# A change to a kernel

A Trainium2 kernel in raw Bass. Each change is traced through the code before it is run; then its result is given, and at the end why.

## The inputs

The reference program's inputs, by name, type and shape:

~~~text
L0_attn_x: float32 [4, 512, 256]
L0_attn_Wq: float32 [256, 256]
L0_attn_Wk: float32 [256, 16]
L0_attn_Wv: float32 [256, 16]
L0_attn_Wo: float32 [256, 256]
L0_ffn_gate_w: float32 [8, 256]
L0_ffn_gate_bias: float32 [8]
L0_ffn_shared_gw: float32 [704, 256]
L0_ffn_shared_dw: float32 [256, 352]
L0_ffn_up_w: float32 [8, 352, 256]
L0_ffn_down_w: float32 [8, 256, 176]
L1_attn_in_proj_w: float32 [1280, 256]
L1_attn_dt_in_proj_w: float32 [128, 256]
L1_attn_dt_proj_w: float32 [512, 128]
L1_attn_dt_proj_b: float32 [512]
L1_attn_conv_w: float32 [512, 4]
L1_attn_conv_b: float32 [512]
L1_attn_A_log: float32 [512, 16]
L1_attn_D: float32 [512]
L1_attn_out_proj_w: float32 [256, 512]
L1_ffn_gate_w: float32 [64, 256]
L1_ffn_gu_w: float32 [64, 128, 256]
L1_ffn_dp_w: float32 [64, 256, 64]
L1_ffn_sh_gate_w: float32 [64, 256]
L1_ffn_sh_up_w: float32 [64, 256]
L1_ffn_sh_down_w: float32 [256, 64]
L1_ffn_sh_gate1_w: float32 [1, 256]
~~~

## The kernel

This version passes the check below. Parts that the changes do not touch are left out, as marked.

~~~python
from contextlib import ExitStack
import concourse.bass as bass
from concourse import mybir
P = 128
ALU = mybir.AluOpType
ACT = mybir.ActivationFunctionType
AX = mybir.AxisListType
F32 = mybir.dt.float32
F32R = mybir.dt.float32r
BF16 = mybir.dt.bfloat16
U32 = mybir.dt.uint32
NEG = -1.0e30
TAKEN = -3.0e38
RING = 2
WSLOTS = 4
LEAD = 2
DECAYS = 4
def split_rows(tile, rows, expert_rows, experts):
    lo, hi = tile * P, tile * P + P
    cut = next((e * expert_rows for e in range(1, experts + 1) if lo < e * expert_rows < hi), lo + 64)
    return [(0, cut - lo, min(lo // expert_rows, experts)), (cut - lo, P, min(cut // expert_rows, experts))]
def macaron_kernel(nc, a, out):
    NBATCH, SEQ, C = a["L0_attn_x"].shape
    KT = C // P
    NT = SEQ // P
    T = NBATCH * SEQ
    EPS = 1e-5
    HEADS = C // a["L0_attn_Wk"].shape[1]
    HD = a["L0_attn_Wk"].shape[1]
    SCALE = float(HD) ** -0.5
    HPT = P // HD
    E0, G0ROWS, _ = a["L0_ffn_up_w"].shape
    H0 = G0ROWS // 2
    HS = a["L0_ffn_shared_dw"].shape[1]
# ... lines 35 to 39 left out
    PAIRS = E1 // 2
    TILES1 = PAIRS + 1
    R0, R1 = E0 + 1, E1 + 1
    DI, NST = a["L1_attn_A_log"].shape
    DXB = 128
    XH = DXB // NST
    REP = DI // DXB
    JT = DI // P
    OZ, OX, OB, OC = 0, DI, 2 * DI, 2 * DI + DXB
    WIN = OC + DI
    TAPS = a["L1_attn_conv_w"].shape[1]
    REC = 2 * KT * P + C
    assert (SEQ, C, KT, NT, HD, NST, JT, REP, H1, TOP0) == (512, 256, 2, 4, 16, 16, 4, 4, 64, 2)
    with ExitStack() as ctx:
        def sb(name, shape, dt=F32):
            return ctx.enter_context(nc.sbuf_tensor(name, shape, dt))
        def sem(name):
            return ctx.enter_context(nc.semaphore(name))
        wrec0 = nc.dram_tensor("wrec0", (TILES0, P, 2 * REC), F32, kind="Internal").ap()
        wrec1 = nc.dram_tensor("wrec1", (TILES1, P, 2 * REC), F32, kind="Internal").ap()
        route_t = nc.dram_tensor("route_t", (R1, T), F32, kind="Internal").ap()
# ... lines 61 to 109 left out
        XPAD = SEQ + TAPS - 1
        ARENA = RING * XPAD + (NBATCH * KT + 6 * RING + DECAYS + 3) * SEQ
        arena = sb("arena", [P, ARENA])
        wts = [sq[:, c, 1, :] for c in range(RING)]
        def region(at, *dims):
            n = 1
            for d in dims:
                n *= d
            names = "abcd"[:len(dims)]
            v = arena[:, at:at + n]
            if len(dims) > 1:
                v = v.rearrange(f"p ({' '.join(names)}) -> p {' '.join(names)}",
                                **{k: d for k, d in zip(names[1:], dims[1:])})
            return v, at + n
# ... lines 124 to 149 left out
        xact, o = region(o, RING, SEQ)
        dt, o = region(o, RING, SEQ)
        sp_e, o = region(o, SEQ)
        sp_1, o = region(o, SEQ)
# ... lines 154 to 166 left out
        ps = ctx.enter_context(nc.psum_tensor("ps", [P, 8, SEQ], F32))
        x_loaded = sem("x_loaded")
        w_loaded = sem("w_loaded")
        small_loaded = sem("small_loaded")
        consts = sem("consts")
        m_turned = sem("m_turned")
        small_ready = sem("small_ready")
        padded = sem("padded")
        attn_out = sem("attn_out")
        out_turned = sem("out_turned")
        m_kept = sem("m_kept")
        a_ready = sem("a_ready")
        stage_loaded = [sem(f"stage_loaded{i}") for i in range(WSLOTS)]
        rec_turned = sem("rec_turned")
        rec_hi = sem("rec_hi")
        rec_lo = sem("rec_lo")
        rec_stored = [sem(f"rec_stored{i}") for i in range(WSLOTS)]
        e_loaded = [sem(f"e_loaded{i}") for i in range(WSLOTS)]
        e_stored = [sem(f"e_stored{i}") for i in range(WSLOTS)]
        e_turned = sem("e_turned")
        e_hi = sem("e_hi")
        e_lo = sem("e_lo")
        mean_ready = sem("mean_ready")
        centred = sem("centred")
        squared = sem("squared")
        var_ready = sem("var_ready")
        log_done = sem("log_done")
        rstd_ready = sem("rstd_ready")
        xn_ready = sem("xn_ready")
        xn_hi = sem("xn_hi")
        xn_lo = sem("xn_lo")
        logits_ready = sem("logits_ready")
        route_dve = sem("route_dve")
        route_exp = sem("route_exp")
        route_ready = sem("route_ready")
        route_turned = sem("route_turned")
        route_kept = sem("route_kept")
        route_stored = sem("route_stored")
        wrec_in = [sem(f"wrec_in{i}") for i in range(WSLOTS)]
        wbc_in = [sem(f"wbc_in{i}") for i in range(RING)]
        gate_ready = sem("gate_ready")
        up_ready = sem("up_ready")
        silu_done = sem("silu_done")
        prod_done = sem("prod_done")
        weighted = sem("weighted")
        hid_hi = sem("hid_hi")
        hid_lo = sem("hid_lo")
        down_done = sem("down_done")
        x_updated = sem("x_updated")
        xn_copied = sem("xn_copied")
        qkv_ready = sem("qkv_ready")
        q_kept = sem("q_kept")
        k_kept = sem("k_kept")
        v_kept = sem("v_kept")
        score_ready = sem("score_ready")
        max_found = sem("max_found")
        negmax = sem("negmax")
        prob_ready = sem("prob_ready")
        prob_turned = sem("prob_turned")
        probT_kept = sem("probT_kept")
        pv_done = sem("pv_done")
        inv_ready = sem("inv_ready")
        o_normed = sem("o_normed")
        o_turned = sem("o_turned")
        o_kept = sem("o_kept")
        b_ready = sem("b_ready")
        b_hi = sem("b_hi")
        b_lo = sem("b_lo")
        dt_in_ready = sem("dt_in_ready")
        dt_in_kept = sem("dt_in_kept")
        bq_in = [sem(f"bq_in{j}") for j in range(JT)]
        proj_ready = sem("proj_ready")
        proj_taken = sem("proj_taken")
        diagonals = sem("diagonals")
        dt_abs = sem("dt_abs")
        dt_exp = sem("dt_exp")
        dt_one = sem("dt_one")
        dt_lost = sem("dt_lost")
        dt_log = sem("dt_log")
        dt_sum = sem("dt_sum")
        dt_done = sem("dt_done")
        dtx_done = sem("dtx_done")
        skip_set = sem("skip_set")
        c_lo = sem("c_lo")
        b_spread = sem("b_spread")
        c_spread = sem("c_spread")
        decay_ready = sem("decay_ready")
        bx_done = sem("bx_done")
        scanned = sem("scanned")
        hc_done = sem("hc_done")
        y_added = sem("y_added")
        y_gated = sem("y_gated")
        y_out = sem("y_out")
        stored = sem("stored")
        past_sp, past_pool, past_pe, past_dve = (sem(f"past_{e}") for e in ("sp", "pool", "pe", "dve"))
        out_kept = sem("out_kept")
        block = ctx.enter_context(nc.Block())
        F0A, ATT, F0B, F1A, SSM, F1B = range(6)
        ROUTED = {F0A: 0, F0B: 1, F1A: 2, F1B: 3}
        TILES = {F0A: TILES0, F0B: TILES0, F1A: TILES1, F1B: TILES1}
        FFNS = [F0A, F0B, F1A, F1B]
        PAIRS_OF = NBATCH // 2
        NCONST = 24
        D0 = 18
        D1 = 15
        def tiles_before(layer, pr):
            return sum(PAIRS_OF * TILES[f] for f in FFNS if f < layer) + pr * TILES[layer]
        def slot_uses(layer, s):
            return len([t for t in range(TILES[layer]) if t % WSLOTS == s])
        def slot_count(layer, pr, s):
            return sum(PAIRS_OF * slot_uses(f, s) for f in FFNS if f < layer) + pr * slot_uses(layer, s)
        def ring_uses(layer, s):
            return len([t for t in range(TILES[layer]) if t % RING == s])
        def ring_count(layer, pr, s):
            return sum(PAIRS_OF * ring_uses(f, s) for f in FFNS if f < layer) + pr * ring_uses(layer, s)
        def dve_route_before(layer, chunk):
            n = 0
            for f in FFNS:
                if f < layer:
                    n = n + NBATCH * (D0 if f in (F0A, F0B) else D1)
            return n + chunk * (D0 if layer in (F0A, F0B) else D1)
        def ROUTED_EXP(layer, chunk):
            return ROUTED[layer] * NBATCH + chunk
        def x_before(layer):
            return KT * NBATCH * layer + (KT * (NBATCH * (JT - 1) + 1) if layer > SSM else 0)
        JOBS = 5
        PROJ_BANK = (4, 5, 4, 5, 4)
        PARTS = (1, KT, TAPS, KT, KT)
        JOB_NAMES = ("dt", "x", "conv", "C", "z")
        PE_AT = {"dt": 0, "x": 1, "put": 3, "conv": 5, "C": 10, "z": 13}
        ACT_AT = {"skip": 2, "dt": 3, "x": 5, "log": 7, "conv": 12, "C": 12, "z": 14}
        POOL_AT = {"dtx": 13}
        DVE_AT = {"add": 5, "one": 6, "sum": 8, "done": 9, "C": 12}
        STEPS = JT * NST
        NPREP = TILES0 + 1
        EPB = PAIRS // NBATCH
        def weight_pieces(g):
            if g == TILES0:
                return [(0, H1, a["L1_ffn_sh_gate_w"], a["L1_ffn_sh_up_w"], a["L1_ffn_sh_down_w"])]
            found, r, end = [], g * P, min(g * P + P, ROWS0)
            up, down = a["L0_ffn_up_w"], a["L0_ffn_down_w"]
            shared, sdown = a["L0_ffn_shared_gw"], a["L0_ffn_shared_dw"]
            while r < end:
                e = min(r // H0, E0)
                i = r - e * H0
                m = min((H0 if e < E0 else HS) - i, end - r)
                if e < E0:
                    w = up[e, i:i + m, :], up[e, H0 + i:H0 + i + m, :], down[e, :, i:i + m]
                else:
                    w = shared[HS + i:HS + i + m, :], shared[i:i + m, :], sdown[:, i:i + m]
                found.append((r - g * P, r - g * P + m, *w))
                r += m
            return found
        def padding(g):
            return {TILES0 - 1: ROWS0 - P * (TILES0 - 1), NPREP - 1: H1}.get(g, P)
        def stage_count(g):
            return 48 * sum(len(weight_pieces(x)) for x in range(g % WSLOTS, g + 1, WSLOTS))
        @block.sync
        def _(sp):
            xr = a["L0_attn_x"].rearrange("b (t p) c -> p (b t) c", p=P)
            sp.dma_start(xnat[:, :].rearrange("p (t c) -> p t c", c=C), xr[:, 0:8, :]).then_inc(x_loaded, 16)
            sp.dma_start(xnat2[:, :].rearrange("p (t c) -> p t c", c=C), xr[:, 8:16, :]).then_inc(x_loaded, 16)
            sp.dma_start(st_in, a["L1_attn_in_proj_w"].rearrange("(r p) c -> p r c", p=P)).then_inc(w_loaded, 16)
            sp.dma_start(st_dtin, a["L1_attn_dt_in_proj_w"]).then_inc(w_loaded, 16)
            sp.dma_start(st_dt, a["L1_attn_dt_proj_w"].rearrange("(j p) c -> p j c", p=P)).then_inc(w_loaded, 16)
            sp.dma_start(st_out, a["L1_attn_out_proj_w"].rearrange("(k p) c -> p k c", p=P)).then_inc(w_loaded, 16)
            sp.dma_start(st_g0[0:E0, :], a["L0_ffn_gate_w"]).then_inc(w_loaded, 16)
            sp.dma_start(st_g1[0:E1, :], a["L1_ffn_gate_w"]).then_inc(w_loaded, 16)
            sp.dma_start(st_g1[E1:R1, :], a["L1_ffn_sh_gate1_w"]).then_inc(w_loaded, 16)
            def store_record(g):
                sp.wait_ge(rec_lo, g + 1 + RING)
                dst = wrec0[g] if g < TILES0 else wrec1[PAIRS]
                sp.dma_start(dst, wslot[:, g % WSLOTS, :, :].rearrange("p h w -> p (h w)").bitcast(F32)
                             ).then_inc(rec_stored[g % WSLOTS], 16)
            for g in range(NPREP):
                s = g % WSLOTS
                if g >= WSLOTS:
                    sp.wait_ge(rec_turned, g - WSLOTS + 1)
                for first, end, gate, up, down in weight_pieces(g):
                    dst = stage[:, s, 2, :].rearrange("p (k r) -> p k r", k=KT)[:, :, first:end]
                    sp.dma_start(stage[first:end, s, 0, :], gate).then_inc(stage_loaded[s], 16)
                    sp.dma_start(stage[first:end, s, 1, :], up).then_inc(stage_loaded[s], 16)
                    sp.dma_start(dst, down.rearrange("(k p) r -> p k r", p=P)).then_inc(stage_loaded[s], 16)
                if g >= WSLOTS:
                    store_record(g - WSLOTS)
            for g in range(NPREP - WSLOTS, NPREP):
                store_record(g)
            for s in range(WSLOTS):
                sp.wait_ge(rec_stored[s], 16 * len(range(s, NPREP, WSLOTS)))
            sp.sem_inc(route_stored, 16 * RING)
            for s in range(WSLOTS):
                sp.sem_inc(e_stored[s], 16)
            def route_out(layer, c, chunk, routed):
                sp.wait_ge(route_kept, routed + 1)
                sp.sem_inc(past_sp, 1)
                rows = R0 if layer in (F0A, F0B) else R1
                sp.dma_start(route_t.rearrange("r (b s) -> r b s", s=SEQ)[0:rows, chunk, :],
                             wts[c][0:rows, :]).then_inc(route_stored, 16)
            def load_record(layer, t, s, g):
                src = wrec0 if layer in (F0A, F0B) else wrec1
                sp.wait_ge(down_done, 2 * (g - WSLOTS + 1) + RING)
                sp.sem_inc(past_sp, 1)
                sp.dma_start(wslot[:, s, :, :].rearrange("p h w -> p (h w)").bitcast(F32), src[bass.ds(t, 1), :, :].rearrange("t p w -> (t p) w")).then_inc(wrec_in[s], 16)
            def load_routing(pr, r, g, pieces):
                sp.wait_ge(weighted, 2 * (g - RING + 1) + RING)
                sp.sem_inc(past_sp, 1)
                for lo, hi, row in pieces:
                    src = route_t.rearrange("r (q s) -> r q s", s=SEQ)[bass.ds(row, 1), bass.ds(2 * pr, 2), :]
                    sp.dma_start(wbc[lo:hi, r, :, :], src.broadcast_to([hi - lo, 2, SEQ])).then_inc(wbc_in[r], 16)
            def ffn(layer):
                n = TILES[layer]
                with sp.Fori(0, PAIRS_OF) as pr:
                    base = tiles_before(layer, pr)
                    sp.wait_ge(down_done, 2 * base + RING)
                    sp.sem_inc(past_sp, 1)
                    for t in range(WSLOTS):
                        src = wrec0 if layer in (F0A, F0B) else wrec1
                        sp.dma_start(wslot[:, t, :, :].rearrange("p h w -> p (h w)").bitcast(F32), src[t]).then_inc(wrec_in[t], 16)
                    for c in range(2):
                        route_out(layer, c, 2 * pr + c, ROUTED[layer] * NBATCH + 2 * pr + c)
                    sp.wait_ge(route_stored, 16 * (ROUTED[layer] * NBATCH + 2 * pr) + 32 + 16 * RING)
                    sp.sem_inc(past_sp, 1)
                    if layer in (F0A, F0B):
                        for t in range(n):
                            load_routing(pr, t % RING, base + t, split_rows(t, ROWS0, H0, E0))
                            if WSLOTS <= t + LEAD < n:
                                load_record(layer, t + LEAD, (t + LEAD) % WSLOTS, base + t + LEAD)
                    else:
                        rows = [(2 * t, 2 * t + 1) if t < PAIRS else (E1, E1) for t in range(n)]
                        first, turns = WSLOTS - LEAD, PAIRS // WSLOTS - 1
                        for t in range(first):
                            load_routing(pr, t % RING, base + t, [(0, H1, rows[t][0]), (H1, P, rows[t][1])])
                        with sp.Fori(0, turns) as i:
                            for u in range(WSLOTS):
                                t = WSLOTS * i + first + u
                                load_routing(pr, (first + u) % RING, base + t, [(0, H1, 2 * t), (H1, P, 2 * t + 1)])
                                load_record(layer, t + LEAD, u, base + t + LEAD)
                        for t in range(WSLOTS * turns + first, n):
                            load_routing(pr, t % RING, base + t, [(0, H1, rows[t][0]), (H1, P, rows[t][1])])
                            if t + LEAD < n:
                                load_record(layer, t + LEAD, (t + LEAD) % WSLOTS, base + t + LEAD)
            def expert_records():
                gu, dp = a["L1_ffn_gu_w"], a["L1_ffn_dp_w"]
                sp.wait_ge(xn_ready, KT * NBATCH * (ATT + 1))
                with sp.Fori(0, PAIRS // WSLOTS) as h:
                    for u in range(WSLOTS):
                        E = WSLOTS * h + u
                        sp.wait_ge(e_turned, E + 1)
                        sp.sem_inc(past_sp, 1)
                        for q in range(2):
                            e = bass.ds(2 * E + q, 1)
                            rows = slice(q * H1, q * H1 + H1)
                            sp.dma_start(estage[u][rows, 0, :], gu[e, 0:H1, :].rearrange("e i c -> (e i) c")).then_inc(e_loaded[u], 16)
                            sp.dma_start(estage[u][rows, 1, :], gu[e, H1:2 * H1, :].rearrange("e i c -> (e i) c")).then_inc(e_loaded[u], 16)
                            sp.dma_start(estage[u][:, 2, :].rearrange("p (k r) -> p k r", k=KT)[:, :, rows],
                                         dp[e, :, :].rearrange("e (k p) r -> p (e k) r", p=P)).then_inc(e_loaded[u], 16)
                    for u in range(WSLOTS):
                        E = WSLOTS * h + u
                        sp.wait_ge(e_lo, E + 2)
                        sp.sem_inc(past_sp, 1)
                        sp.dma_start(wrec1[bass.ds(E, 1), :, :].rearrange("t p w -> (t p) w"),
# ... lines 428 to 431 left out
                def move_b(b, j):
                    rows = slice(2 * NST * j, 2 * NST * (j + 1))
                    sp.dma_start(bqh[:, j, :].bitcast(F32), bh_all[rows, b, :].bitcast(F32)).then_inc(bq_in[j], 16)
                    sp.dma_start(bql[:, j, :].bitcast(F32), bl_all[rows, b, :].bitcast(F32)).then_inc(bq_in[j], 16)
# ... lines 436 to 488 left out
        TURNED = turned_groups()
        NX = NBATCH * KT
        def turned_after(g):
            per = -(-len(TURNED) // NPREP)
            return list(enumerate(TURNED))[per * g:per * g + per]
        UNITS = []
# ... lines 495 to 498 left out
        NU = len(UNITS)
        PER_PAIR = NU // EPB
        @block.gpsimd
        def _(pool):
            done = [0]
            def link(ins):
                done[0] += 1
                ins.then_inc(consts, 1)
                pool.wait_ge(consts, done[0])
# ... lines 508 to 549 left out
            def weigh(q, c, r):
                pool.wait_ge(prod_done, q + 1 + RING)
                pool.wait_ge(hid_lo, q + 1)
                pool.tensor_tensor(iw[:, c, :], prod[:, c, :], wbc[:, r, c, :], ALU.mult).then_inc(weighted, 1)
            def tile(layer, pr, t, r, nth, base):
                pool.wait_ge(wbc_in[r], 32 * (ring_count(layer, pr, r) + nth + 1))
                for c in range(2):
                    weigh(2 * (base + t) + c, c, r)
            def ffn(layer):
                n = TILES[layer]
                with pool.Fori(0, PAIRS_OF) as pr:
                    base = tiles_before(layer, pr)
                    with pool.Fori(0, n // RING) as i:
                        for u in range(RING):
                            tile(layer, pr, RING * i + u, u, i, base)
                    for t in range(n // RING * RING, n):
                        tile(layer, pr, t, t % RING, t // RING, base)
            def ssm():
                def times_x(N, r):
                    pool.wait_ge(proj_taken, JOBS * N + 3 + RING)
                    pool.wait_ge(dt_done, N + 1)
                    pool.tensor_tensor(dtx[:, r, :], dt[:, r, :], xact[:, r, :], ALU.mult).then_inc(dtx_done, 1)
                times_x(0, 0)
                with pool.Fori(0, NBATCH) as b:
# ... lines 574 to 585 left out
            def attention():
                pool.wait_ge(xn_ready, KT * NBATCH * (ATT + 1))
                pool.tensor_copy(xn[:, 0, :, :], xns[:, 0, :, :]).then_inc(xn_copied, 1)
                with pool.Fori(0, NBATCH - 1) as b:
                    pool.wait_ge(qkv_ready, 4 * b + 4)
                    pool.sem_inc(past_pool, 1)
                    pool.tensor_copy(xn[:, 0, :, :], xns[:, b + 1, :, :]).then_inc(xn_copied, 1)
# ... lines 593 to 599 left out
        def _(pe):
# ... lines 601 to 629 left out
            def product(bank, pairs, start=True, stop=True):
                for n, (w, v) in enumerate(pairs):
                    last = pe.matmul(bank, w, v, start=start and n == 0, stop=stop and n == len(pairs) - 1)
                return last
            def normalise(layer, b, c, x_count):
                R = layer * NBATCH + b
                pe.wait_ge(x_updated, x_count + 1)
                product(ps[:, 4 + c, :], [(ones[:], xT[:, k, b, :]) for k in range(KT)]).then_inc(mean_ready, 1)
                return R
            def variance(R, c):
                pe.wait_ge(squared, R + 1)
                product(ps[:, 6 + c, :], [(ones[:], sq[:, c, k, :]) for k in range(KT)]).then_inc(var_ready, 1)
            def normalise_all(layer):
                for b in range(0, NBATCH, 2):
                    if b:
                        pe.wait_ge(centred, KT * (layer * NBATCH + b))
                    Rs = [normalise(layer, b + c, c, x_before(layer)) for c in range(2)]
                    if b:
                        pe.wait_ge(log_done, layer * NBATCH + b)
                    for c in range(2):
                        variance(Rs[c], c)
            def route(layer, R, c, routed):
                gw, E = (gw0, E0) if layer in (F0A, F0B) else (gw1, R1)
                pe.wait_ge(xn_ready, KT * (R + 1))
                for i in range(NT):
                    last = product(ps[:, 2 + c, i * E:i * E + E],
                                   [(xn[:, c, k, i * P:i * P + P], gw[:, k, :]) for k in range(KT)])
                last.then_inc(logits_ready, 1)
            def route_turn(layer, c, routed):
                rows = R0 if layer in (F0A, F0B) else R1
                pe.wait_ge(route_ready, routed + 2)
                for i in range(NT):
                    last = pe.transpose(ps[0:rows, c, i * P:i * P + P], wr[:, i, 0:rows], ident[:])
                last.then_inc(route_turned, 1)
            def gate_up(q, c, s):
                pe.wait_ge(silu_done, q + 1)
                for w, bank, free, ready in ((0, 4 + c, silu_done, gate_ready), (1, 6 + c, prod_done, up_ready)):
                    if w:
                        pe.wait_ge(prod_done, q + 1)
                    pairs = []
                    for k in range(KT):
                        at = slice((2 * k + w) * P, (2 * k + w + 1) * P)
                        pairs += [(wslot[:, s, 0, at], xnh[:, c, k, :]), (wslot[:, s, 0, at], xnl[:, c, k, :]),
                                  (wslot[:, s, 1, at], xnh[:, c, k, :])]
                    product(ps[:, bank, :], pairs).then_inc(ready, 1)
            def down(q, c, s, start=False, stop=False):
                pe.wait_ge(hid_lo, q + 1 + RING)
                for k in range(KT):
                    at = slice(2 * KT * P + k * P, 2 * KT * P + k * P + P)
                    for n, (w, v) in enumerate(((wslot[:, s, 0, at], iwh[:, c, :]), (wslot[:, s, 0, at], iwl[:, c, :]),
                                                (wslot[:, s, 1, at], iwh[:, c, :]))):
                        last = pe.matmul(ps[:, 2 * c + k, :], w, v, start=start and n == 0, stop=stop and n == 2,
                                         skip_group_check=True)
                last.then_inc(down_done, 1)
# ... lines 684 to 694 left out
                    def both(t, s, sprev, nth):
                        pe.wait_ge(wrec_in[s], 16 * (slot_count(layer, pr, s) + nth + 1))
                        for c in range(2):
                            down(2 * (base + t) - 2 + c, c, sprev)
                            gate_up(2 * (base + t) + c, c, s)
# ... lines 700 to 720 left out
                        down(2 * (base + n) - 2 + c, c, (n - 1) % WSLOTS, stop=True)
            def attention():
                normalise_all(ATT)
                pe.wait_ge(centred, KT * NBATCH * (ATT + 1))
                pe.wait_ge(log_done, NBATCH * (ATT + 1))
                with pe.Fori(0, NBATCH) as b:
                    pe.wait_ge(xn_copied, b + 1)
                    product(ps[:, 2, :], [(wk[:, k, :, :].rearrange("p m d -> p (m d)"), xn[:, 0, k, :]) for k in range(KT)]).then_inc(qkv_ready, 1)
                    pe.wait_ge(e_lo, EPB * b + 1)
                    for m in range(KT):
                        product(ps[:, m, :], [(wq[:, k, m * P:m * P + P], xn[:, 0, k, :]) for k in range(KT)]).then_inc(qkv_ready, 1)
                    for i in range(NT):
                        last = product(ps[:, 3, i * HD:i * HD + HD],
                                       [(xn[:, 0, k, i * P:i * P + P], wv[:, k, :]) for k in range(KT)])
                    last.then_inc(qkv_ready, 1)
                    pe.wait_ge(q_kept, KT * (b + 1))
                    pe.wait_ge(k_kept, HPT * (b + 1))
                    pe.wait_ge(v_kept, b + 1)
                    def scores(u):
                        U = NU * b + u
                        pe.wait_ge(prob_ready, U + 1)
                        for i, h, at, n in UNITS[u]:
                            pe.matmul(ps[:, 4 + u % RING, at * P:(at + n) * P], qT[:, h // HPT, i * P:i * P + P],
                                      kpad[:, h % HPT, 0:n * P], start=True, stop=False)
                            last = pe.matmul(ps[:, 4 + u % RING, (at + n - 1) * P:(at + n) * P], identb[:], maskb[:],
                                             start=False, stop=True)
                        last.then_inc(score_ready, 1)
                    def turn(u):
                        U = NU * b + u
                        pe.wait_ge(prob_ready, U + 1 + RING)
                        pe.wait_ge(probT_kept, U + 1)
                        for m in range(NT):
                            last = pe.transpose(ps[:, 6 + u % RING, m * P:m * P + P], prob[:, u % RING, m * P:m * P + P], ident[:])
                        last.then_inc(prob_turned, 1)
                    def values(u):
                        U = NU * b + u
                        pe.wait_ge(probT_kept, U + 1 + RING)
                        for i, h, at, n in UNITS[u]:
                            col = (i % 2) * C + h * HD
                            last = product(ps[:, 2 + i // 2, col:col + HD],
                                           [(probT[:, u % RING, (at + m) * P:(at + m + 1) * P], vt[:, m, :]) for m in range(n)])
                        last.then_inc(pv_done, 1)
                    def turn_experts(i):
                        s = i % WSLOTS
                        pe.wait_ge(e_loaded[s], 96 * (EPB // WSLOTS * b + i // WSLOTS) + 96)
                        pe.wait_ge(e_lo, EPB * b + i + 1)
                        for w in range(2):
                            for k in range(KT):
                                pe.transpose(ps[:, 0, (2 * k + w) * P:(2 * k + w + 1) * P], estage[s][:, w, k * P:k * P + P], ident[:])
                        for k in range(KT):
                            last = pe.transpose(ps[:, 1, k * P:k * P + P], estage[s][:, 2, k * P:k * P + P], ident[:])
                        last.then_inc(e_turned, 1)
                    for u in range(NU + 3):
                        if u < NU:
                            scores(u)
                        if u < NU and u % PER_PAIR == 1:
                            turn_experts(u // PER_PAIR)
                        if 2 <= u < NU + 2:
                            turn(u - 2)
                        if u >= 3:
                            values(u - 3)
                    pe.wait_ge(o_normed, 2 * (b + 1))
                    for m in range(KT):
                        for i in range(NT):
                            last = pe.transpose(ps[:, 4 + m, i * P:i * P + P], osb[:, i, m * P:m * P + P], ident[:])
                        last.then_inc(o_turned, 1)
                    pe.wait_ge(o_kept, KT * (b + 1))
                    for k in range(KT):
                        last = product(ps[:, 6 + k, :], [(wo[:, m, k * P:k * P + P], oT[:, m, :]) for m in range(KT)])
                    last.then_inc(attn_out, 1)
            def ssm():
                normalise_all(SSM)
                for b in range(NBATCH):
                    if b >= 2:
                        pe.wait_ge(b_lo, b - 1)
                        pe.wait_ge(dt_in_kept, b - 1)
                    pe.wait_ge(xn_ready, KT * (SSM * NBATCH + b + 1))
                    product(ps[:, (2 * b) % 4, :], [(w_in[:, k, OB:OB + P], xns[:, b, k, :]) for k in range(KT)]).then_inc(b_ready, 1)
                    product(ps[:, (2 * b + 1) % 4, :], [(w_dtin[:, k, :], xns[:, b, k, :]) for k in range(KT)]).then_inc(dt_in_ready, 1)
                def project(N, m, b, j, part):
                    if part == 0:
                        pe.wait_ge(proj_taken, JOBS * N + max(m, 1) + 1)
                        if m == 0:
                            pe.wait_ge(dt_in_kept, NBATCH)
                        if m == 2:
                            pe.wait_ge(proj_taken, JOBS * N + 2 + RING)
                        pe.sem_inc(past_pe, 1)
                    if m == 0:
                        w, v = w_dt[:, j * P:(j + 1) * P], dt_in[:, b, :]
                    elif m == 2:
                        w, v = convd[:, TAPS * j + part, :], xpad[:, j % RING, part:part + SEQ]
                    else:
                        at = {1: OX, 3: OC, 4: OZ}[m] + j * P
                        w, v = w_in[:, part, at:at + P], xns[:, b, part, :]
                    last = pe.matmul(ps[:, PROJ_BANK[m], :], w, v, start=part == 0, stop=part == PARTS[m] - 1,
                                     skip_group_check=True)
                    if part == PARTS[m] - 1:
                        last.then_inc(proj_ready, 1)
                def put_out(J, j, k):
                    if k == 0:
                        pe.wait_ge(y_gated, J + 1)
                        pe.wait_ge(x_updated, x_before(SSM) + KT * J + 1)
                    pe.matmul(ps[:, 6 + k, :], w_out[:, (j - 1) % JT, k * P:k * P + P], xact[:, (j - 1) % RING, :]).then_inc(y_out, 1)
                pe.wait_ge(diagonals, JT * TAPS)
                pe.wait_ge(centred, KT * NBATCH * (SSM + 1))
                pe.wait_ge(log_done, NBATCH * (SSM + 1))
                for m in range(JOBS):
                    for part in range(PARTS[m]):
                        project(0, m, 0, 0, part)
                pe.wait_ge(b_lo, NBATCH)
                with pe.Fori(0, NBATCH) as b:
                    after = (b + 1) % NBATCH
                    for j in range(JT):
                        J = JT * b + j
                        ahead = (J + 1, b, j + 1) if j < JT - 1 else (J + 1, after, 0)
                        pe.wait_ge(bq_in[j], 32 * b + 32)
                        pe.wait_ge(c_lo, J + 1)
                        for n in range(NST):
                            s = STEPS * b + NST * j + n
                            pe.wait_ge(bx_done, s + 1)
                            product(ps[:, n % RING, :], [(sel_b[:, n, :], bqh[:, j, :]), (sel_b[:, n, :], bql[:, j, :])]).then_inc(b_spread, 1)
                            pe.wait_ge(hc_done, s + 1)
                            product(ps[:, 2 + n % RING, :], [(sel_c[:, n, :], iwh[:, j % RING, :]), (sel_c[:, n, :], iwl[:, j % RING, :])]).then_inc(c_spread, 1)
                            for m, name in enumerate(JOB_NAMES):
                                if 0 <= n - PE_AT[name] < PARTS[m]:
                                    project(ahead[0], m, ahead[1], ahead[2], n - PE_AT[name])
                            if 0 <= n - PE_AT["put"] < KT:
                                put_out(J, j, n - PE_AT["put"])
                for k in range(KT):
                    put_out(NBATCH * JT, 0, k)
            pe.wait_ge(consts, NCONST)
            pe.wait_ge(small_ready, 3)
            pe.wait_ge(m_kept, len(TURNED))
            pe.wait_ge(rec_lo, NPREP + RING)
            pe.wait_ge(small_loaded, 160)
            ffn(F0A)
            attention()
            ffn(F0B)
            ffn(F1A)
            ssm()
            ffn(F1B)
            pe.wait_ge(x_updated, x_before(6) + 1)
            for g in range(8):
                if g >= RING:
                    pe.wait_ge(out_kept, g - RING + 1)
                for i in range(2):
                    t = 2 * g + i
                    for k in range(KT):
                        last = pe.transpose(ps[:, g % RING, i * C + k * P:i * C + k * P + P],
                                            xT[:, k, t // NT, (t % NT) * P:(t % NT + 1) * P], ident[:])
                last.then_inc(out_turned, 1)
        @block.scalar
        def _(act):
            with nc.allow_non_contiguous_dma(reason="columns of 512 parameters, once"):
                act.dma_start(bias0[:], a["L0_ffn_gate_bias"].rearrange("(o e) -> o e", o=1).broadcast_to([P, E0])).then_inc(small_loaded, 16)
                act.dma_start(conv_w[:], a["L1_attn_conv_w"].rearrange("(j p) k -> p j k", p=P)).then_inc(small_loaded, 16)
                act.dma_start(conv_b[:], a["L1_attn_conv_b"].rearrange("(j p) -> p j", p=P)).then_inc(small_loaded, 16)
                act.dma_start(dt_b[:], a["L1_attn_dt_proj_b"].rearrange("(j p) -> p j", p=P)).then_inc(small_loaded, 16)
                act.dma_start(d_skip[:], a["L1_attn_D"].rearrange("(j p) -> p j", p=P)).then_inc(small_loaded, 16)
                act.dma_start(a_neg[:], a["L1_attn_A_log"].rearrange("(j p) n -> p j n", p=P)).then_inc(small_loaded, 16)
                act.dma_start(wq[:], a["L0_attn_Wq"].rearrange("(k p) n -> p k n", p=P)).then_inc(small_loaded, 16)
                act.dma_start(wo[:], a["L0_attn_Wo"].rearrange("(k p) n -> p k n", p=P)).then_inc(small_loaded, 16)
                act.dma_start(wk[:, :, 0, :], a["L0_attn_Wk"].rearrange("(k p) n -> p k n", p=P)).then_inc(small_loaded, 16)
                act.dma_start(wv[:], a["L0_attn_Wv"].rearrange("(k p) n -> p k n", p=P)).then_inc(small_loaded, 16)
            act.wait_ge(small_loaded, 160)
            act.activation(a_neg[:], a_neg[:], ACT.Exp).then_inc(a_ready, 1)
            for g in range(NPREP):
                s, bank = g % WSLOTS, 2 * (g % RING)
                act.wait_ge(rec_turned, g + 1)
                if g >= WSLOTS:
                    act.wait_ge(rec_stored[s], 16 * (g // WSLOTS))
                act.activation(wslot[:, s, 0, :], ps[:, bank:bank + 2, :].rearrange("p k s -> p (k s)")[:, 0:REC],
                               ACT.Copy).then_inc(rec_hi, 1)
            act.sem_inc(silu_done, RING)
            act.sem_inc(proj_taken, RING)
            act.sem_inc(prob_ready, RING)
            def spread(layer, b, cs, into=None):
                R = [layer * NBATCH + b + c for c in cs]
                for c in cs:
                    act.wait_ge(centred, KT * (R[c] + 1))
                    act.activation(sq[:, c, :, :], xn[:, c, :, :] if into is None else into[c], ACT.Square).then_inc(squared, 1)
                for c in cs:
                    act.wait_ge(var_ready, R[c] + 1)
                    act.activation(sq[:, c, 0, :], ps[:, 6 + c, :], ACT.Ln, bias=epsc[:, 0:1]).then_inc(log_done, 1)
                for c in cs:
                    act.wait_ge(log_done, R[c] + 1)
                    act.activation(sq[:, c, 0, :], sq[:, c, 0, :], ACT.Exp, scale=-0.5).then_inc(rstd_ready, 1)
                return R
            def spread_all(layer):
                for b in range(0, NBATCH, 2):
                    if b:
                        act.wait_ge(xn_ready, KT * (layer * NBATCH + b))
                    spread(layer, b, (0, 1), [xns[:, b + c, :, :] for c in range(2)])
            def silu(q, c):
                act.wait_ge(gate_ready, q + 1)
                act.wait_ge(prod_done, q + 1)
                act.activation(gact[:, c, :], ps[:, 4 + c, :], ACT.Silu).then_inc(silu_done, 1)
            def hidden_hi(q, c):
                act.wait_ge(weighted, q + 1 + RING)
                act.wait_ge(down_done, q + 1)
                act.activation(iwh[:, c, :], iw[:, c, :], ACT.Copy).then_inc(hid_hi, 1)
            def ffn(layer):
                n = TILES[layer]
                with act.Fori(0, PAIRS_OF) as pr:
                    base = tiles_before(layer, pr)
                    R = spread(layer, 2 * pr, (0, 1))
                    for c in range(2):
                        act.wait_ge(xn_ready, KT * (R[c] + 1))
                        act.activation(xnh[:, c, :, :], xn[:, c, :, :], ACT.Copy).then_inc(xn_hi, 1)
                    for c in range(2):
                        routed = ROUTED[layer] * NBATCH + 2 * pr + c
                        if layer in (F0A, F0B):
                            act.wait_ge(logits_ready, routed + 1)
                            act.wait_ge(route_ready, routed + 1)
                            act.activation(ex[:, :, 0:E0], ps[:, 2 + c, 0:NT * E0].rearrange("p (i e) -> p i e", i=NT),
                                           ACT.Exp, scale=-1.0).then_inc(route_exp, 1)
                        else:
                            act.wait_ge(route_dve, dve_route_before(layer, 2 * pr + c) + 11)
                            act.activation(ex[:, :, 0:E1], ex[:, :, 0:E1], ACT.Exp)
                            act.activation(ex[:, :, E1:R1], lg[:, :, E1:R1], ACT.Exp, scale=-1.0).then_inc(route_exp, 1)
                    for c in range(2):
                        routed = ROUTED[layer] * NBATCH + 2 * pr + c
                        rows = R0 if layer in (F0A, F0B) else R1
                        act.wait_ge(route_turned, routed + 2)
                        act.wait_ge(route_stored, 16 * routed + 16)
                        act.activation(wts[c][0:rows, :], ps[0:rows, c, :], ACT.Copy).then_inc(route_kept, 1)
                    act.activation(tiny[:, 0:1], epsc[:, 0:1], ACT.Silu)
                    with act.Fori(0, n) as t:
                        for c in range(2):
                            silu(2 * (base + t) + c, c)
                            hidden_hi(2 * (base + t) + c, c)
            def attention():
                spread_all(ATT)
                with act.Fori(0, NBATCH) as b:
                    for m in range(KT):
                        act.wait_ge(qkv_ready, 4 * b + m + 2)
                        act.activation(qT[:, m, :], ps[:, m, :], ACT.Copy).then_inc(q_kept, 1)
                    act.wait_ge(qkv_ready, 4 * (b + 1))
                    act.activation(vt[:, :, :], ps[:, 3, 0:NT * HD].rearrange("p (i d) -> p i d", i=NT), ACT.Copy).then_inc(v_kept, 1)
                    act.wait_ge(inv_ready, b + 1)
                    for u in range(NU):
                        U, r = NU * b + u, u % RING
                        act.wait_ge(negmax, U + 1)
                        act.wait_ge(prob_turned, U + 1)
                        for p, (i, h, at, n) in enumerate(UNITS[u]):
                            last = act.activation(prob[:, r, at * P:(at + n) * P], ps[:, 4 + r, at * P:(at + n) * P], ACT.Exp,
                                                  bias=nb[:, r, p:p + 1], scale=SCALE, accum_out=psums[:, i, h:h + 1])
                        last.then_inc(prob_ready, 1)
                        if u % PER_PAIR == 2:
                            i = u // PER_PAIR
                            act.wait_ge(e_turned, EPB * b + i + 1 + WSLOTS)
                            act.wait_ge(e_stored[i % WSLOTS], 16 * (EPB // WSLOTS * b + i // WSLOTS) + 16)
                            act.activation(wslot[:, i % WSLOTS, 0, :], ps[:, 0:2, :].rearrange("p k s -> p (k s)")[:, 0:REC],
                                           ACT.Copy).then_inc(e_hi, 1)
                    for m in range(KT):
                        act.wait_ge(o_turned, KT * b + m + 1)
                        act.activation(oT[:, m, :], ps[:, 4 + m, :], ACT.Copy).then_inc(o_kept, 1)
            def ssm():
                spread_all(SSM)
                for b in range(NBATCH):
                    act.wait_ge(b_ready, b + 1)
# ... lines 982 to 984 left out
                def take(N, m, r, j, ring):
                    act.wait_ge(proj_ready, JOBS * N + m + 1)
                    bank = ps[:, PROJ_BANK[m], :]
                    if m == 0:
                        act.activation(dt[:, r, :], bank, ACT.Identity, bias=dt_b[:, j:j + 1]).then_inc(proj_taken, 1)
                    elif m == 1:
                        if ring:
                            act.wait_ge(bx_done, NST * (N - 1) + RING)
                        act.activation(xpad[:, r, TAPS - 1:XPAD], bank, ACT.Copy).then_inc(proj_taken, 1)
                    elif m == 2:
                        if ring:
                            act.wait_ge(y_out, KT * N)
                        act.activation(xact[:, r, :], bank, ACT.Silu, bias=conv_b[:, j:j + 1]).then_inc(proj_taken, 1)
                    elif m == 3:
                        if ring:
                            act.wait_ge(c_spread, NST * (N - 1) + RING)
                        act.activation(iwh[:, r, :], bank, ACT.Copy).then_inc(proj_taken, 1)
                    else:
                        if ring:
                            act.wait_ge(y_gated, N)
                        act.activation(zg[:, r, :], bank, ACT.Silu).then_inc(proj_taken, 1)
                def exp_abs(N, r, ring):
                    act.wait_ge(proj_taken, JOBS * N + 1 + RING)
                    if ring:
                        act.wait_ge(dt_done, N)
                    act.activation(sp_e, dt[:, r, :], ACT.Abs).then_inc(dt_abs, 1)
                    act.wait_ge(dt_abs, N + 1)
                    act.activation(sp_e, sp_e, ACT.Exp, scale=-1.0).then_inc(dt_exp, 1)
                def log_one(N):
                    act.wait_ge(dt_one, N + 1)
                    act.activation(sp_l, sp_1, ACT.Ln).then_inc(dt_log, 1)
                for m in range(JOBS):
                    take(0, m, 0, 0, False)
                exp_abs(0, 0, False)
                log_one(0)
                act.activation(tiny[:, 1:2], epsc[:, 0:1], ACT.Exp)
                with act.Fori(0, NBATCH) as b:
                    for j in range(JT):
# ... lines 1023 to 1025 left out
                        for n in range(NST):
                            s = STEPS * b + NST * j + n
                            act.wait_ge(scanned, s + 1)
                            act.activation(da[:, n % DECAYS, :], dt[:, r, :], ACT.Exp, scale=a_neg[:, j, n:n + 1]).then_inc(decay_ready, 1)
                            if n == ACT_AT["skip"]:
                                act.wait_ge(dtx_done, J + 1)
                                act.activation(xact[:, r, :], xact[:, r, :], ACT.Copy, scale=d_skip[:, j:j + 1]).then_inc(skip_set, 1)
                            if n == ACT_AT["dt"]:
                                take(N, 0, rn, jn, True)
                                exp_abs(N, rn, True)
                            if n == ACT_AT["x"]:
                                take(N, 1, rn, jn, True)
                            if n == ACT_AT["log"]:
                                log_one(N)
                            if n == ACT_AT["conv"]:
                                take(N, 2, rn, jn, True)
                            if n == ACT_AT["C"]:
                                take(N, 3, rn, jn, True)
                            if n == ACT_AT["z"]:
                                take(N, 4, rn, jn, True)
            ffn(F0A)
# ... lines 1047 to 1052 left out
        def _(dve):
# ... lines 1054 to 1079 left out
            def centre(layer, b, cs, into=None):
                for c in cs:
                    dve.wait_ge(mean_ready, layer * NBATCH + b + c + 1)
                    for k in range(KT):
                        v = xn[:, c, k, :] if into is None else into[c][:, k, :]
                        dve.tensor_tensor(v, xT[:, k, b + c, :], ps[:, 4 + c, :], ALU.subtract).then_inc(centred, 1)
            def scale(layer, b, cs, into=None):
                for c in cs:
                    dve.wait_ge(rstd_ready, layer * NBATCH + b + c + 1)
                    for k in range(KT):
                        v = xn[:, c, k, :] if into is None else into[c][:, k, :]
                        dve.tensor_tensor(v, v, sq[:, c, 0, :], ALU.mult).then_inc(xn_ready, 1)
            def normalise_all(layer):
                for b in range(0, NBATCH, 2):
                    into = [xns[:, b + c, :, :] for c in range(2)]
                    centre(layer, b, (0, 1), into)
                    scale(layer, b, (0, 1), into)
            def route(layer, chunk, c):
# ... lines 1098 to 1100 left out
                def link(ins):
                    done[0] += 1
                    ins.then_inc(route_dve, 1)
                    return ins
                def after():
                    dve.wait_ge(route_dve, start + done[0])
                dve.wait_ge(logits_ready, routed + 1)
                if layer in (F0A, F0B):
                    E = E0
# ... lines 1110 to 1134 left out
                else:
                    E = E1
# ... lines 1137 to 1165 left out
            def multiply(q, c):
                dve.wait_ge(up_ready, q + 1)
                dve.wait_ge(silu_done, q + 1 + RING)
                dve.wait_ge(weighted, q + 1)
                dve.tensor_tensor(prod[:, c, :], gact[:, c, :], ps[:, 6 + c, :], ALU.mult).then_inc(prod_done, 1)
            def hidden_lo(q, c):
                dve.wait_ge(hid_hi, q + 1)
                dve.wait_ge(down_done, q + 1)
                dve.tensor_tensor(iwl[:, c, :], iw[:, c, :], iwh[:, c, :], ALU.subtract).then_inc(hid_lo, 1)
# ... lines 1175 to 1196 left out
            def attention():
                normalise_all(ATT)
                with dve.Fori(0, NBATCH) as b:
# ... lines 1200 to 1202 left out
                    for u in range(NU + 2):
                        U, r = NU * b + u, u % RING
                        if u < NU:
                            dve.wait_ge(score_ready, U + 1)
                            S = ps[:, 4 + r, :]
# ... lines 1208 to 1244 left out
            def ssm():
# ... lines 1246 to 1255 left out
                def split_c(N, r):
                    dve.wait_ge(proj_taken, JOBS * N + 4 + RING)
                    dve.tensor_tensor(iwl[:, r, :], ps[:, 5, :], iwh[:, r, :], ALU.subtract).then_inc(c_lo, 1)
                def one_plus(N):
                    dve.wait_ge(dt_exp, N + 1)
                    dve.tensor_scalar(sp_1, sp_e, 1.0, None, ALU.add).then_inc(dt_one, 1)
                    dve.wait_ge(dt_one, N + 1)
                    dve.scalar_tensor_tensor(sp_e, sp_1, -1.0, sp_e, ALU.add, ALU.subtract).then_inc(dt_lost, 1)
                def softplus_sum(N, r):
                    dve.wait_ge(dt_log, N + 1)
                    dve.scalar_tensor_tensor(dt[:, r, :], dt[:, r, :], 0.0, sp_l, ALU.max, ALU.add).then_inc(dt_sum, 1)
                def softplus_done(N, r):
                    dve.wait_ge(dt_sum, N + 1)
                    dve.wait_ge(dt_lost, N + 1)
                    dve.tensor_tensor(dt[:, r, :], dt[:, r, :], sp_e, ALU.subtract).then_inc(dt_done, 1)
                def add_out(J, b):
                    for k in range(KT):
                        x = xT[:, k, b, :]
                        dve.wait_ge(y_out, KT * J + k + 1)
                        dve.wait_ge(x_updated, x_before(SSM) + KT * J + 1)
                        dve.tensor_tensor(x, ps[:, 6 + k, :], x, ALU.add).then_inc(x_updated, 1)
# ... lines 1277 to 1284 left out
                        def read_out(n):
                            s = STEPS * b + NST * j + n
                            dve.wait_ge(scanned, s + 1 + DECAYS)
                            dve.wait_ge(c_spread, s + 1 + RING)
                            dve.wait_ge(y_added, s + 1)
                            dve.tensor_tensor(hc[:, n % RING, :], hst[:, n % RING, :], ps[:, 2 + n % RING, :], ALU.mult).then_inc(hc_done, 1)
# ... lines 1291 to 1323 left out
def kernel(**inputs):
# ... lines 1325 to 1329 left out
    for name, value in inputs.items():
        v = np.ascontiguousarray(value)
        arrays[f"in_{name}"] = v
        aps[name] = nc.dram_tensor(f"in_{name}", v.shape, mybir.dt.from_np(v.dtype), kind="ExternalInput").ap()
    out = nc.dram_tensor("out", inputs["L0_attn_x"].shape, F32, kind="ExternalOutput").ap()
# ... lines 1335 to 1338 left out
~~~

## The check

Each version is built for the chip and then run in the instruction-level simulator with its race detector on. The run must end, and the outputs must be finite and agree with the reference within bounds. A version can fail by a data race, a semaphore race, a deadlock, NaN or inf, wrong values, a read of memory that it has not written, or a refusal by the build. The simulator fills memory that was never written with NaN and refuses most reads of bytes that still belong to an earlier tile. The race detector takes semaphore waits and drains, with what follows from them, as order. Queue order serves between TensorE's matmuls and transposes, except in the row-tile case below; on another engine it does not order a compute instruction's write after an earlier compute instruction's read, whatever the distance. It also counts as data races, when nothing orders them, two engines on one PSUM bank and 32-partition quadrant, reads included; two matmuls from different row tiles of one tiling mode into one bank and quadrant; and two Pool instructions in which different Q7 cores both read or both write the same 16 partitions, the cores being counted from each operand's start partition. A wait on an engine's compute instruction covers its earlier compute instructions. Most reads of SBUF or PSUM bytes last written under another tensor's name are refused, padding included.

## Change 1, to the kernel above

~~~diff
--- before.py
+++ after.py
@@ -294,7 +294,7 @@
         PARTS = (1, KT, TAPS, KT, KT)
         JOB_NAMES = ("dt", "x", "conv", "C", "z")
         PE_AT = {"dt": 0, "x": 1, "put": 3, "conv": 5, "C": 10, "z": 13}
-        ACT_AT = {"skip": 2, "dt": 3, "x": 5, "log": 7, "conv": 12, "C": 12, "z": 14}
+        ACT_AT = {"skip": 2, "dt": 3, "x": 5, "log": 7, "conv": 12, "C": 12, "z": 15}
         POOL_AT = {"dtx": 13}
         DVE_AT = {"add": 5, "one": 6, "sum": 8, "done": 9, "C": 12}
         STEPS = JT * NST
~~~

### Trace

1. The diff has one hunk, one value: `ACT_AT["z"]` goes from 14 to 15. It moves `take(N, 4, rn, jn, True)` on the Scalar queue one step later. Touched: PSUM bank `PROJ_BANK[4]` = 4 (read), `zg[:, r, :]` (written), `proj_ready` and `y_gated` (waited), `proj_taken` (incremented). No shape, slot or count changes.

2. Does the projection still precede the take? `PE_AT["z"]` is 13 and `PARTS[4]` is KT = 2, so the z matmuls go out at n = 13 and n = 14, and the second does `last.then_inc(proj_ready, 1)`. The take waits `proj_ready, JOBS * N + 5`. At n = 15 this is met no later than before. Order of takes stays dt 3, x 5, conv 12, C 12, z 15, so every `proj_taken` value still names the same job, and Scalar alone adds to it after the initial `act.sem_inc(proj_taken, RING)`.

3. Can the later take stall a cycle? For the next job, `project` with m = 0 waits `proj_taken, JOBS * N + 2`. For N = 2 that is 12, or 10 takes after the initial 2: z of job 1 included. Tensor reaches this at J = 1, n = 0. Scalar reaches that z at J = 0, n = 15, after `scanned, s + 1` with s = 15, the value 16. `read_out` waits `scanned, s + 1 + DECAYS`, so four increments are initial and 16 means scans 0 to 11 are done. Those need only Tensor spreads from n = 11 or earlier. `y_gated, N` = 1 at this trip precedes the `y_gated, J + 1` = 2 that `put_out` wants at J = 1. Nothing waits backwards, and no deadlock appears.

4. Is bank 4 safe inside the loop? Middle trip, J = 7, N = 8: the z take reads bank 4 at n = 15; the next bank 4 writer is dt of N = 9 at J = 8, n = 0, waiting `proj_taken` 47, which is 45 takes, all of jobs 0 to 8. That includes this z. `split_c` reads bank 5 and `put_out` writes 6 and 7, so neither meets it. The bank is closed by that wait within the loop.

5. Is `zg` safe? Job N reuses the slot of N - 2, and `act.wait_ge(y_gated, N)` guards the overwrite. The gating lines are left out. A reader of job J's value comes after scans of J, whose decays are queued behind the take at J - 1, n = 15; a wait on those decays covers the take.

6. Last trip: b = 3, j = 3, J = 15. `ahead` is (16, 0, 0), so an unused sixteenth job is still projected, and Scalar still takes it. At n = 15, Scalar now issues the decay for s = 255 with `decay_ready`, and only then `take(16, 4, ...)`, which reads bank 4. No dt of job 17 follows, so step 4's wait has no counterpart. Who writes bank 4 next?

7. Tensor leaves the loop, runs `put_out(NBATCH * JT, 0, k)` and enters `ffn(F1B)`. There `normalise` does `pe.wait_ge(x_updated, x_count + 1)` and writes `ps[:, 4 + c, :]`, bank 4 for c = 0. `x_before(5)` is 8 * 5 + 2 * 13 = 66, matching layer F1B after `add_out`'s 17 rounds with the base shifted by the layer formula: 40 + 34 = 74 is `x_before(6)`.

8. Correction to step 7: for layer 5 the formula gives 8 * 5 + 26 = 66, while 34 increments from `x_before(4)` = 32 also give 66. The wait is 67, so all additions, including J = 16, are done.

9. What does that chain cover on Scalar? Final `x_updated` comes from `y_out`, which waits `y_gated` 17, gating of J = 15, thus scan 255 and decay 255. Formerly z of job 16 was issued at n = 14, before decay 255, so waiting on that decay covered it. Now it is behind decay 255 and the chain does not reach it. `times_x` and `split_c` wait for counts 3 and 4 of a job, short of z. No printed line before the mean matmul waits for `proj_taken` 87. Lines 684 to 694 of Tensor's `ffn` and the end of the Vector `ssm` are left out.

10. The PSUM page of the Trainium skill says a TensorE write and a ScalarE read of one bank and quadrant at once collide, without arbitration. Both accesses cover all partitions of bank 4.

11. Forecast: the last, unused z take and F1B's first mean product on bank 4 are left unordered by the printed lines, a PSUM data race. Values would probably be untouched in `zg`, and no hang is seen. A wait in the omitted lines is the remaining doubt.

Verdict before the run: it fails with a data race (chance of passing: 17 in 100).

### Result

The version failed with a data race.

~~~text
PsumBankConflict: PSUM bank conflict (core 0): PE WRITE(ps) and the earlier Activation READ(ps) both use PSUM bank 4, partitions 0-31, and nothing orders them: the earlier instruction is Activation instruction #1345 and engine PE is only synchronized with Activation instructions through #1344.
Prior Instruction I-8861 : ACT Activation wait:S[y_gated]>=R[Activation_tmp_8676] out=[dt.float32@arena_set:[[14854, 128], [1, 512]]] in=[dt.float32@ps_set+2048:[[4096, 128], [1, 512]], 0, 1, 0] func=ActivationFunctionType.Silu  update:S[proj_taken]++1
Current Instruction I-6670 :  PE Matmult wait:S[x_updated]>=67 out=[dt.float32@ps_set+2048:[[4096, 128], [1, 512]]] in=[dt.float32@xT_set:[[4096, 128], [1, 512]], dt.float32@ones_set:[[128, 128], [1, 128]]] start_tensor_calc=True stop_tensor_calc=False tile_size=(128, 128) tile_position=(0, 0) 
~~~

## Trying a fix

Steps 6, 7 and 9 found this fault. Activation instruction #1345 is the unused z take of job 16, reading bank 4; decay 255 precedes it, so `x_updated` 67 covers Activation only through #1344. Tensor must also wait for take 85, `proj_taken` 87. Before the final `put_out`, that wait also enters the `y_out` and `x_updated` chain.

~~~diff
--- before.py
+++ after.py
@@ -847,4 +847,5 @@
                             if 0 <= n - PE_AT["put"] < KT:
                                 put_out(J, j, n - PE_AT["put"])
+                pe.wait_ge(proj_taken, JOBS * (NBATCH * JT + 1) + RING)
                 for k in range(KT):
                     put_out(NBATCH * JT, 0, k)
~~~

The count is 5 * 17 + 2 = 87, the final total, so it names the last z take exactly. That take needs `y_gated` 16 and the projection already issued, not the final `put_out`, so no cycle forms. Waiters on the final `y_out` or `x_updated` inherit the order. The remaining risk is an arena user in left-out lines that overlaps `zg` and waits only for the last gating or scan. Chance of passing: 88 in 100.

The patched version passed the check.

The run confirms that waiting for `proj_taken` 87 before the last `put_out` calls closes the race and ends without deadlock; the patched version was not run on a chip. The patch cures the fault. It gives up the overlap of the last z take with those two output products, which the reported race did not require: by the printed code, the same wait directly after them would also stand before the mean product on bank 4. That placement was not run. The forecast's arena risk was a guess at left-out lines.

## Why change 1 failed

The PSUM page of the Trainium skill gives the deciding rule: a TensorE write and a ScalarE read of one bank and quadrant at once collide with an error, unarbitrated. Before the change, the last z take stood ahead of the final decay, so the wait chain through that decay covered it. The hazard is thus real on a chip, although the long chain after the decay makes overlap unlikely; not run.

The trace in hindsight. The forecast was right, by the right cause. Steps 6 and 9 decided it.

Step 7's "40 + 34 = 74 is `x_before(6)`" is a true sum, but it is the count after F1B and does not show the match it is offered for: the 34 additions start from `x_before(4)` = 32 and end at 66. Step 8 puts that right.

The counts 47 and 87 and the decay number 255 recount correctly. The ordinal in step 6 is off: job 16 is the seventeenth, counted from job 0. Step 5 and the link from `y_gated` 17 to decay 255 rested on left-out lines. The message settles step 9's doubt about an unseen wait, and the patched version passed once the missing wait stood there. Step 11's "probably be untouched in `zg`" was a guess, which the results do not test.

To carry over. When an instruction is moved past another on its queue, find the later waits that covered it only through that neighbour, and check the last trip of a prefetching loop, where the next job's own wait is missing.
